# A change to a kernel

A Trainium2 kernel in Tile for eight cores. Each change is traced through the code before it is run; then its result is given, and at the end why.

## The inputs

From the reference program:

~~~python
kernel_name = 'mk_prb_d1_jaxref_r4_c99b77'
~~~

The reference program's inputs, by name, type and shape, before any split over the cores:

~~~text
L0_attn_hidden_states: bfloat16 [4, 2048, 256]
L0_attn_Wq: bfloat16 [256, 256]
L0_attn_bq: bfloat16 [256]
L0_attn_Wk: bfloat16 [256, 256]
L0_attn_bk: bfloat16 [256]
L0_attn_Wv: bfloat16 [256, 256]
L0_attn_bv: bfloat16 [256]
L0_attn_Wo: bfloat16 [256, 256]
L0_attn_bo: bfloat16 [256]
L0_ffn_wg: bfloat16 [256, 16]
L0_ffn_bg: bfloat16 [16]
L0_ffn_w1: bfloat16 [16, 256, 64]
L0_ffn_b1: bfloat16 [16, 64]
L0_ffn_w2: bfloat16 [16, 64, 256]
L0_ffn_b2: bfloat16 [16, 256]
L0_ffn_gamma: bfloat16 [256]
L0_ffn_beta: bfloat16 [256]
~~~

## The kernel

This version passes the check below.

~~~python
import numpy as np
import ml_dtypes
import concourse.bass as bass
from concourse import mybir
BF = mybir.dt.bfloat16
F32 = mybir.dt.float32
F32R = mybir.dt.float32r
I32 = mybir.dt.int32
A = mybir.ActivationFunctionType
OP = mybir.AluOpType
AX = mybir.AxisListType
ET = mybir.EngineType
ALPHA = 3.6
L_LO, L_HI = 1e-30, 1e30
QBS = [(0, 512, range(4)), (512, 256, range(4)), (768, 256, (0, 1)), (768, 128, (2, 3)), (896, 128, (2, 3))]
WIDTH = 1536
def input_shard_spec():
    return {"L0_attn_hidden_states": (("core_a", "core_b"), None, None)}
def _table():
    r = np.arange(128)
    ident = np.eye(128)
    blk = (r[:, None] // 32 == r[None, :] // 32)
    cmask = (r[None, :] == 32 * (r[:, None] // 32) + 16)
    g16 = (r[:, None] % 16 == r[None, :] % 16)
    tri = r[:, None] < r[None, :]
    col16 = (r % 32 == 16)[:, None]
    return np.concatenate([ident, blk, cmask, col16, g16, tri], axis=1).astype(ml_dtypes.bfloat16)
def kernel(tc, ins, outs):
    from contextlib import ExitStack
    with ExitStack() as st:
        st.enter_context(tc.manual_schedule(engines={ET.PE, ET.Activation, ET.DVE, ET.Pool}))
        _body(tc, ins, outs, st)
def _body(tc, ins, outs, st):
    from contextlib import ExitStack
    nc = tc.nc
    names = ["hidden_states", "Wq", "bq", "Wk", "bk", "Wv", "bv", "Wo", "bo"]
    x, Wq, bq, Wk, bk, Wv, bv, Wo, bo = [ins["L0_attn_" + n] for n in names]
    wg, bg, w1, b1, w2, b2, gamma, beta = [
        ins["L0_ffn_" + n] for n in ["wg", "bg", "w1", "b1", "w2", "b2", "gamma", "beta"]]
    out = outs[0]
    GROUPS = [list(range(8))]
    V, S, G, P, Y = nc.vector, nc.scalar, nc.gpsimd, nc.tensor, nc.sync
    tab = nc.inline_tensor(_table(), name="const_tab")
    halves = nc.inline_tensor(np.repeat(np.arange(8) % 2, 128).reshape(8, 128, 1).astype(np.float32), name="half_tab")
    cp = st.enter_context(tc.tile_pool(name="const", bufs=1))
    pm = st.enter_context(tc.psum_pool(name="pm", bufs=1, reuse_waits="tile"))
    qtmp = st.enter_context(tc.tile_pool(name="qtmp", bufs=2, reuse_waits="tile"))
    ph = st.enter_context(tc.tile_pool(name="phase", bufs=1, reuse_waits="tile"))
    pre = ExitStack()
    wp = pre.enter_context(tc.tile_pool(name="wp", bufs=1))
    cols = [0]
    def mm(o, l, r, start, stop, **k):
        cols[0] += r.free_size() * r.partition_size() // 128
        P.matmul(o, lhsT=l, rhs=r, start=start, stop=stop, **k)
    def tr(o, i, idn):
        cols[0] += 128
        P.transpose(o, i, idn)
    pid = nc.sync.partition_id()
    half = nc.sync.snap(pid % 2)
    other = nc.sync.snap(1 - half)
    x_sb = cp.tile([128, 2, 8, 256], BF, name="x_sb")
    xs = x_sb[:].rearrange("p o t d -> p (o t) d")
    xv = x.rearrange("b (h p t) d -> (b h) p t d", h=2, p=128)
    def xload(o, t0):
        hv = half if o == 0 else other
        Y.dma_start(out=x_sb[:, o, t0:t0 + 4], in_=xv[bass.ds(hv, 1)][:, :, t0:t0 + 4, :].rearrange("o p t d -> p (o t) d"))
    consts = cp.tile([128, 641], BF, name="consts")
    wn = {nm: (cp if nm == "o" else wp).tile([128, 2, 256], BF, name="wn_" + nm) for nm in "kqvo"}
    def wload(nm, w, eng):
        eng.dma_start(out=wn[nm][:], in_=w.rearrange("(c p) d -> p c d", p=128))
    w1_bf = wp.tile([128, 2, 16, 64], BF, name="w1_bf")
    S.dma_start(out=consts[:, 0:385], in_=tab[:, 0:385])
    xload(0, 0)
    wload("k", Wk, S)
    wload("q", Wq, S)
    xload(0, 4)
    rows = wp.tile([1, 512], BF, name="rows")
    Y.dma_start(out=rows[:, 0:256], in_=bq.rearrange("(o n) -> o n", o=1))
    wload("v", Wv, Y)
    b1_row = wp.tile([1, 1024], BF, name="b1_row")
    for c in range(2):
        Y.dma_start(out=w1_bf[:, c], in_=w1[:, c * 128:(c + 1) * 128, :].rearrange("e p f -> p e f"))
    xload(1, 0)
    xload(1, 4)
    Y.dma_start(out=b1_row[:], in_=b1.rearrange("(o e) f -> o (e f)", o=1))
    wload("o", Wo, Y)
    Y.dma_start(out=consts[:, 385:641], in_=tab[:, 385:641])
    h_sb = cp.tile([128, 1], F32, name="h_sb")
    Y.dma_start(out=h_sb[:], in_=halves[bass.ds(pid, 1)].rearrange("o p k -> p (o k)"))
    wg_sb = cp.tile([128, 2, 16], BF, name="wg_sb")
    Y.dma_start(out=wg_sb[:], in_=wg.rearrange("(c p) e -> p c e", p=128))
    bv_row = cp.tile([1, 256], BF, name="bv_row")
    Y.dma_start(out=bv_row[:], in_=bv.rearrange("(o n) -> o n", o=1))
    def bcast(ap1d, n, name):
        t = cp.tile([128, n], BF, name=name)
        Y.dma_start(out=t[:], in_=ap1d[:].partition_broadcast(128))
        return t
    bg_b = bcast(bg, 16, "bg_b")
    w2_sb = cp.tile([128, 8, 256], BF, name="w2_sb")
    Y.dma_start(out=w2_sb[:], in_=w2.rearrange("(c two) f d -> (two f) c d", two=2))
    b2_sb = cp.tile([16, 256], BF, name="b2_sb")
    Y.dma_start(out=b2_sb[:], in_=b2[:, :])
    bo_b = bcast(bo, 256, "bo_b")
    ga_b = bcast(gamma, 256, "ga_b")
    be_b = bcast(beta, 256, "be_b")
    ident, blk, cmask = consts[:, 0:128], consts[:, 128:256], consts[:, 256:384]
    g16, tri = consts[:, 385:513], consts[:, 513:641]
    WkT = cp.tile([128, 2, 4, 4, 32], F32R, name="WkT", tag="WkT")
    WqT = cp.tile([128, 2, 4, 4, 32], F32R, name="WqT", tag="WqT")
    WvT = cp.tile([128, 2, 256], F32R, name="WvT")
    WoT = cp.tile([128, 2, 256], BF, name="WoT")
    xn = cp.tile([128, 8, 256], F32R, name="xn")
    xnT = cp.tile([128, 2, 2048], F32R, name="xnT", tag="big")
    v_aug = cp.tile([128, 16, 16, 32], BF, name="v_aug")
    k_aug = [cp.tile([128, 2048], F32R, name=f"k_aug{g}") for g in range(4)]
    q_aug = [cp.tile([128, 1024], F32R, name=f"q_aug{g}") for g in range(4)]
    hT = cp.tile([128, 8, 1024], BF, name="hT")
    kap = cp.tile([128, 4], F32, name="kap")
    bd = cp.tile([128, 4, 128], BF, name="bd")
    cb = cp.tile([128, 4], F32, name="cb")
    bq_pad = cp.tile([128, 4], F32, name="bq_pad")
    b1_sb = cp.tile([128, 8], F32, name="b1_sb")
    col16 = cp.tile([128, 1], F32, name="col16")
    identr = cp.tile([128, 128], F32R, name="identr")
    identf = cp.tile([128, 128], F32, name="identf")
    st6 = cp.tile([128, 16, 6], F32, name="st6")
    mv = cp.tile([128, 16, 2], F32, name="mv")
    rstd = cp.tile([128, 16], F32, name="rstd")
    nmr = cp.tile([128, 16], F32, name="nmr")
    eps = cp.tile([128, 1], F32, name="eps")
    mhalf = cp.tile([128, 4], F32, name="mhalf")
    okall = cp.tile([128, 8, 16], F32, name="okall")
    V.memset(okall[:], 1.0)
    okl = cp.tile([128, 5], F32, name="okl")
    lcp = cp.tile([128, 8, 16], F32, name="lcp")
    w1_sb = wp.tile([128, 2, 1024], F32R, name="w1_sb")
    sq = wp.tile([128, 2, 2, 512], BF, name="sq")
    onec = wp.tile([128, 1], BF, name="onec")
    def misc(dt=F32, n=512):
        return pm.tile([128, n], dt, name="mi", tag="mi")
    def bank2():
        return pm.tile([128, 512], F32, name="av", tag="av")
    def kproj_mm(g, tch, ps):
        for c in range(2):
            mm(ps, WkT[:, c, g].rearrange("p h i -> p (h i)"), xnT[:, c, tch * 512:(tch + 1) * 512], c == 0, c == 1)
    def kproj_ev(g, tch, ps):
        V.tensor_scalar(k_aug[g][:, tch * 512:(tch + 1) * 512], ps, col16[:, 0:1], None, OP.add)
    def qproj_a(g, qh, ps):
        for c in range(2):
            mm(ps, WqT[:, c, g].rearrange("p h i -> p (h i)"), xnT[:, c, qh * 512:(qh + 1) * 512], c == 0, c == 1)
        qs = qproj_ev(g, ps)
        return qs, square(qs, G)
    def qproj_ev(g, ps):
        qs = qtmp.tile([128, 512], F32, name="qs")
        V.tensor_scalar(qs[:], ps, bq_pad[:, g:g + 1], 0.25, OP.add, OP.mult)
        return qs
    def square(qs, eng):
        q2 = qtmp.tile([128, 512], BF, name="q2")
        eng.tensor_tensor(q2[:], qs[:], qs[:], OP.mult)
        return q2
    def qproj_b(g, qh, qs, q2, cps):
        mm(cps, bd[:, g, :], q2[:], True, True)
        V.scalar_tensor_tensor(q_aug[g][:, qh * 512:(qh + 1) * 512], cps, cb[:, g:g + 1], qs[:], OP.add, OP.add)
    with tc.psum_pool(name="pp", bufs=3, reuse_waits="tile") as pp:
        def duo(dt=F32):
            return pp.tile([128, 1024 if dt != BF else 2048], dt, name="duo", tag="duo")
        V.memset(eps[:], 1e-5)
        warm = wp.tile([128, 1], F32, name="warm")
        S.activation(warm[:], eps[:], A.Sqrt)
        zero = wp.tile([128, 512], BF, name="zero")
        V.memset(zero[:], 0.0)
        V.memset(WkT[:].bitcast(F32), 0.0)
        V.memset(WqT[:].bitcast(F32), 0.0)
        V.memset(onec[:], 1.0)
        V.memset(mhalf[:], -0.5)
        phalf = wp.tile([128, 4], F32, name="phalf")
        V.memset(phalf[:], 0.5)
        bqp = wp.tile([1, 4, 4, 32], BF, name="bqp")
        V.memset(bqp[:], 0.0)
        G.memset(v_aug[:, 0:2, :, 16:32], 1.0)
        G.memset(sq[:], 0.0)
        V.tensor_copy(identr[:], ident)
        V.tensor_copy(col16[:], consts[:, 384:385])
        def warmup(n, ps=None):
            ps = misc() if ps is None else ps
            for _ in range(n):
                mm(ps[:, 0:512], zero[:, 0:128], zero[:], True, True)
        def aggr(t):
            V.bn_aggr(mv[:, t, :], st6[:, t, :])
        def stats(t0, n):
            for t in range(t0, t0 + n):
                V.bn_stats(st6[:, t, :], xs[:, t, :])
                if t > t0:
                    aggr(t - 1)
            aggr(t0 + n - 1)
        def root_own(t0):
            S.activation(rstd[:, t0:t0 + 4], mv[:, t0:t0 + 4, 1], A.Sqrt, bias=eps[:, 0:1])
        def rn_other(t0):
            r4 = rstd[:, t0:t0 + 4]
            G.tensor_scalar(r4, mv[:, t0:t0 + 4, 1], 1e-5, None, OP.add)
            G.tensor_tensor(r4, r4, mhalf[:], OP.pow)
        def norm(eng, dst, t):
            if eng is S:
                S.activation(dst, xs[:, t, :], A.Identity, bias=nmr[:, t:t + 1], scale=rstd[:, t:t + 1])
            else:
                eng.tensor_scalar(dst, xs[:, t, :], mv[:, t, 0:1], rstd[:, t:t + 1], OP.subtract, OP.mult)
        def transp(t0, order):
            tps = [misc()[:].bitcast(F32R), bank2()[:].bitcast(F32R)]
            for j in order:
                for c in range(2):
                    tr(tps[c][:, j * 128:(j + 1) * 128], xn[:, t0 + j, c * 128:(c + 1) * 128], identr[:])
            return [(xnT[:, c, t0 * 128:t0 * 128 + 512], tps[c]) for c in range(2)]
        def wtrans(nm):
            ps = duo(BF)
            for dc in range(2):
                for fc in range(2):
                    tr(ps[:, dc * 256 + fc * 128:dc * 256 + (fc + 1) * 128], wn[nm][:, fc, dc * 128:(dc + 1) * 128], ident)
            src = ps[:, 0:512].rearrange("p (c f) -> p c f", c=2)
            if nm == "v":
                return WvT[:], src
            dst = (WkT if nm == "k" else WqT)[:].rearrange("p c g h i -> p c (g h) i")[:, :, :, 0:16]
            S.copy(dst, src.rearrange("p c (h i) -> p c h i", i=16))
        def expert_mm(ps, c8, qh):
            for c in range(2):
                mm(ps[:, qh * 512:(qh + 1) * 512], w1_sb[:, c, c8 * 128:(c8 + 1) * 128],
                   xnT[:, c, qh * 512:(qh + 1) * 512], c == 0, c == 1)
        def gelu(ps, c8):
            S.activation(hT[:, c8, :], ps[:], A.Gelu, bias=b1_sb[:, c8:c8 + 1])
        def expert_in(c8):
            ps = duo()
            for qh in range(2):
                expert_mm(ps, c8, qh)
            gelu(ps, c8)
        warmup(4)
        wtrans("k")
        wtrans("q")
        warmup(3)
        wv_copy = wtrans("v")
        for i, w in enumerate((WkT, WqT)):
            wv_ = w[:].rearrange("p c g h i -> p c (g h) i")[:, :, :, 0:16]
            G.tensor_tensor(sq[:, i].rearrange("p c (h i) -> p c h i", i=32)[:, :, :, 0:16], wv_, wv_, OP.mult)
        stats(0, 4)
        root_own(0)
        V.bn_stats(st6[:, 4, :], xs[:, 4, :])
        V.tensor_copy(bqp[:, :, :, 0:16], rows[:, 0:256].rearrange("o (g h i) -> o g h i", g=4, h=4))
        V.reciprocal(rstd[:, 0:4], rstd[:, 0:4])
        aggr(4)
        V.scalar_tensor_tensor(nmr[:, 0:4], mv[:, 0:4, 0], -1.0, rstd[:, 0:4], OP.mult, OP.mult)
        for c in range(2):
            G.tensor_copy(w1_sb[:, c], w1_bf[:, c].rearrange("p e f -> p (e f)"))
        norm(S, xn[:, 0], 0)
        norm(V, xn[:, 2], 2)
        norm(V, xn[:, 3], 3)
        norm(S, xn[:, 1], 1)
        S.copy(*wv_copy)
        warmup(3)
        kps = duo()
        for i in range(2):
            for g in range(4):
                for c in range(2):
                    mm(kps[:, i * 4 + g:i * 4 + g + 1], sq[:, i, c, g * 128:(g + 1) * 128], onec[:], c == 0, c == 1)
        for g in range(4):
            mm(kps[:, 16 + g:17 + g], bqp[:, g].rearrange("o h i -> o (h i)"), onec[0:1, :], True, True)
        warmup(3)
        halves_ = transp(0, (0, 2, 3, 1))
        stats(5, 3)
        root_own(4)
        for half_ in halves_:
            S.copy(*half_)
        S.activation(warm[:], eps[:], A.Gelu)
        t1 = wp.tile([128, 4], F32, name="t1")
        t2 = wp.tile([128, 4], BF, name="t2")
        V.tensor_copy(kap[:], kps[:, 0:4])
        V.tensor_copy(bq_pad[:], kps[:, 16:20])
        V.tensor_tensor(t1[:], bq_pad[:], bq_pad[:], OP.mult)
        V.reciprocal(rstd[:, 4:8], rstd[:, 4:8])
        norm(V, xn[:, 4], 4)
        norm(G, xn[:, 7], 7)
        V.tensor_tensor(t1[:], t1[:], kps[:, 4:8], OP.add)
        for t in range(5, 7):
            norm(V, xn[:, t], t)
        V.scalar_tensor_tensor(nmr[:, 4:8], mv[:, 4:8, 0], -1.0, rstd[:, 4:8], OP.mult, OP.mult)
        V.scalar_tensor_tensor(t2[:], t1[:], 0.0625, kap[:], OP.mult, OP.mult)
        vm, qk = duo(), duo()
        mps = vm[:, 512:1024]
        warmup(2, vm)
        qps = qk[:, 0:512]
        for c in range(2):
            mm(qps, WqT[:, c, 0].rearrange("p h i -> p (h i)"), xnT[:, c, 0:512], c == 0, c == 1)
        halves_ = transp(4, (0, 1, 3, 2))
        mm(mps[:, 0:4], blk, t2[:], True, True)
        for c8 in range(8):
            mm(mps[:, 8 + c8:9 + c8], b1_row[:, c8 * 128:(c8 + 1) * 128], onec[0:1, :], True, True)
        e0 = duo()
        expert_mm(e0, 0, 0)
        S.copy(*halves_[0])
        V.tensor_copy(*halves_[1])
        expert_mm(e0, 0, 1)
        V.tensor_copy(b1_sb[:], mps[:, 8:16])
        mu = wp.tile([128, 4], F32, name="mu")
        V.tensor_scalar(mu[:], mps[:, 0:4], 1e-12, None, OP.max)
        G.tensor_tensor(mu[:], mu[:], phalf[:], OP.pow)
        gelu(e0, 0)
        expert_in(1)
        qs = qproj_ev(0, qps)
        q2 = square(qs, V)
        expert_in(2)
        rmu = wp.tile([128, 4], F32, name="rmu")
        V.reciprocal(rmu[:], mu[:])
        V.tensor_scalar(cb[:], mu[:], col16[:, 0:1], -0.5 * ALPHA, OP.mult, OP.mult)
        V.scalar_tensor_tensor(rmu[:], rmu[:], -0.5 * ALPHA, kap[:], OP.mult, OP.mult)
        for g in range(4):
            V.tensor_scalar(bd[:, g, :], cmask, rmu[:, g:g + 1], None, OP.mult)
        xo = ph.tile([128, 8, 256], F32R, name="xo", tag="base")
        stats(8, 4)
        rn_other(8)
        for c8 in range(3, 8):
            expert_in(c8)
        ps = misc()
        qproj_b(0, 0, qs, q2, ps[:])
        ps = duo()[:, 0:512]
        kproj_mm(0, 0, ps)
        kproj_ev(0, 0, ps)
        for t0, vps in ((0, bank2()), (2, misc())):
            for j in range(2):
                for c in range(2):
                    mm(vps[:, j * 256:(j + 1) * 256], xnT[:, c, (t0 + j) * 128:(t0 + j + 1) * 128], WvT[:, c, :], c == 0, c == 1)
            V.tensor_copy(v_aug[:, t0:t0 + 2, :, 0:16], vps[:].rearrange("p (t h i) -> p t h i", t=2, i=16))
        for t in range(2, 16, 2):
            G.memset(v_aug[:, t:t + 2, :, 16:32], 1.0)
        G.tensor_copy(identf[:], ident)
    pre.close()
    pS = st.enter_context(tc.psum_pool(name="pS", bufs=2, reuse_waits="tile"))
    prb = st.enter_context(tc.tile_pool(name="prb", bufs=4, reuse_waits="tile"))
    osb = st.enter_context(tc.tile_pool(name="osb", bufs=2, reuse_waits="tile"))
    lp = st.enter_context(tc.tile_pool(name="late", bufs=1, reuse_waits="tile"))
    base = ph.tile([128, 8, 256], F32, name="base", tag="base")
    send = lp.tile([128, 8 * 256 + 16], BF, name="send")
    onq = lp.tile([128, 8, 256], BF, name="onq")
    G.memset(onq[:], 0.0)
    maskT = ph.tile([16, 1024], BF, name="maskT")
    def pack(qbs):
        banks = []
        for bi, (q0, w, gs) in enumerate(qbs):
            r = 512 // w
            for g in gs:
                for k0 in range(0, 16, r):
                    for h in range(4):
                        banks.append([(bi, g, k0 + j, h, j * w, w, q0) for j in range(r)])
        chunks = []
        for i in range(0, len(banks), WIDTH // 512):
            part_ = banks[i:i + WIDTH // 512]
            ch = [(u[:4] + (512 * n + u[4],) + u[5:], u[4]) for n, b_ in enumerate(part_) for u in b_]
            ch.sort(key=lambda e: (e[0][0], e[0][1], e[1]))
            chunks.append(([e[0] for e in ch], 512 * len(part_)))
        return chunks
    def normalise(q0, w, g, o):
        nt, t0 = w // 128, q0 // 128
        ps = misc(F32R)
        for t in range(nt):
            tr(ps[:, t * 128:(t + 1) * 128], o[:, t * 128:(t + 1) * 128], identr[:])
        pv = ps[:, 0:w].rearrange("p (t h i) -> p t h i", t=nt, h=4).bitcast(F32)
        lv = lcp[:, t0:t0 + nt, 4 * g:4 * g + 4]
        rl = osb.tile([128, 4, 4], F32, name="rl")
        V.tensor_scalar(lv, pv[:, :, :, 16], 1e-35, None, OP.max)
        V.reciprocal(rl[:, 0:nt], lv)
        dst = onq[:, t0:t0 + nt, g * 64:(g + 1) * 64].rearrange("p t (h i) -> p t h i", h=4)
        V.tensor_tensor(dst, pv[:, :, :, 0:16], rl[:, 0:nt].unsqueeze(3).to_broadcast([128, nt, 4, 16]), OP.mult)
        if q0 + w < 1024 or g < 3:
            within(okall[:, t0:t0 + nt, 4 * g:4 * g + 4], lv)
    def within(ok, lv):
        V.tensor_scalar(ok, lv, L_HI, None, OP.is_le)
        V.scalar_tensor_tensor(ok, lv, L_LO, ok, OP.is_ge, OP.mult)
    def attention(qbs, lanes, done):
        chunks = pack(qbs)
        av, left = {}, {}
        hist = []
        urgent, held, heavy = [], [], [False]
        quads = {}
        def collect(ch, p):
            for (bi, g, kt, h, c, w, q0) in ch[0]:
                quads.setdefault((bi, g, kt), []).append((h, p, c, w))
        def avs(i, drain=False):
            summed = 0
            for key in sorted(k for k in quads if len(quads[k]) == 4):
                bi, g, kt = key
                if (bi, g) not in av:
                    av[bi, g] = pm.tile([128, 512], F32, name="av", tag="av")
                    left[bi, g] = 16
                first, last = left[bi, g] == 16, left[bi, g] == 1
                for h, p, c, w in sorted(quads.pop(key), key=lambda e: e[0]):
                    mm(av[bi, g][32 * h:32 * h + 32, 0:w], v_aug[:, kt, 4 * g + h, :], p[:, c:c + w],
                       first, last, tile_position=(0, 32 * h))
                left[bi, g] -= 1
                summed += 1
                if last:
                    o = osb.tile([128, 512], F32R, name="o")
                    V.tensor_copy(o[:, 0:w], av[bi, g][:, 0:w])
                    urgent.append((i, bi, g, o))
                    if not drain:
                        state["quads"] = summed
                        return True
            state["quads"] = summed
        def step(i):
            if held:
                if next(held[0]) != "hold":
                    held.pop()
                return
            if urgent and urgent[0][0] < i:
                _, bi, g, o = urgent.pop(0)
                q0, w, _ = qbs[bi]
                normalise(q0, w, g, o)
                done(bi, g)
                return
            if i <= 20 or not (lanes[1] or lanes[0]):
                order = (0, 1)
            elif i % 2 and lanes[0]:
                order = (0, 1)
            elif state["heavy"]:
                order = () if i % 4 else (1,)
            else:
                order = (1, 0)
            for ln in order:
                while lanes[ln]:
                    try:
                        if next(lanes[ln][0]) == "hold":
                            held.append(lanes[ln][0])
                        return
                    except StopIteration:
                        lanes[ln].pop(0)
        spare = 0
        for i, ch in enumerate(chunks):
            s = pS.tile([128, WIDTH], F32, name="s")
            for n in (min(spare, 512), spare - 512):
                if n > 0:
                    mm(s[:, 0:n], w2_sb[:, 0, 0:128], w2_sb[:, 0:2].rearrange("p c d -> p (c d)")[:, 0:n], True, True)
            for (bi, g, kt, h, c, w, q0) in ch[0]:
                mm(s[:, c:c + w], k_aug[g][32 * h:32 * h + 32, kt * 128:(kt + 1) * 128],
                   q_aug[g][32 * h:32 * h + 32, q0:q0 + w], True, True, tile_position=(32 * h, 0))
            p = prb.tile([128, WIDTH], BF, name="p")
            S.activation(p[:, :ch[1]], s[:, :ch[1]], A.Exp)
            hist.append((ch, p))
            if len(hist) > 2:
                collect(*hist.pop(0))
            waits = avs(i)
            if i == 0 and lanes[0]:
                fill_v(4, bank2())
                continue
            if i == 1 and lanes[0]:
                step(i)
                fill_v(6, bank2())
                continue
            c0 = cols[0]
            step(i)
            heavy[0] = cols[0] - c0 >= 800
            spare = max(0, ((1024 if waits else 768) if i < 150 else 704) - cols[0] + c0)
        while hist:
            collect(*hist.pop(0))
        avs(len(chunks), True)
        while urgent or any(lanes):
            step(len(chunks) + 1)
    def fill_v(t0, ps=None):
        ps = misc() if ps is None else ps
        for j in range(2):
            for c in range(2):
                mm(ps[:, j * 256:(j + 1) * 256], xnT[:, c, (t0 + j) * 128:(t0 + j + 1) * 128], WvT[:, c, :], c == 0, c == 1)
        V.tensor_copy(v_aug[:, t0:t0 + 2, :, 0:16], ps[:].rearrange("p (t h i) -> p t h i", t=2, i=16))
    def fill_k(tch):
        ps = misc()
        kproj_mm(0, tch, ps[:])
        kproj_ev(0, tch, ps[:])
    def fill_x(t0, c):
        ps = misc(F32R)
        for j in range(4):
            tr(ps[:, j * 128:(j + 1) * 128], xo[:, t0 - 8 + j, c * 128:(c + 1) * 128], identr[:])
        V.tensor_copy(xnT[:, c, t0 * 128:t0 * 128 + 512], ps[:])
    def rest():
        def idle():
            pass
        query = prep_q(1, 0)
        def late():
            for t in range(8, 12):
                norm(V, xo[:, t - 8], t)
        def last():
            stats(12, 4)
            rn_other(12)
            for t in range(12, 16):
                norm(G, xo[:, t - 8], t)
            G.tensor_tensor(nmr[:, 8:16], mv[:, 8:16, 0], rstd[:, 8:16], OP.mult)
            G.tensor_scalar(nmr[:, 8:16], nmr[:, 8:16], -1.0, None, OP.mult)
        for f, *a in [(fill_k, 1), (late,), (last,), (fill_x, 8, 0), (fill_x, 8, 1), (idle,), (fill_k, 2), (idle,), (fill_v, 8),
                      (fill_x, 12, 0), (fill_x, 12, 1), (fill_k, 3), (fill_v, 10), (idle,), (next, query), (fill_v, 12),
                      (prep_k1,), (next, query), (fill_v, 14), (idle,)]:
            f(*a)
            yield
    def prep_k1():
        next(state["keys 1"])
    def prep_k(g):
        for tch in range(4):
            ps = misc()
            kproj_mm(g, tch, ps[:])
            kproj_ev(g, tch, ps[:])
            yield
    def prep_q(g, qh):
        ps = misc()
        qs, q2 = qproj_a(g, qh, ps[:])
        yield
        ps = misc()
        qproj_b(g, qh, qs, q2, ps[:])
        yield
    state = {"heavy": True}
    def gate():
        xT = ph.tile([128, 2, 2048], BF, name="xT", tag="base")
        for hf in range(2):
            for c in range(2):
                ps = misc(BF, 1024)
                for j in range(8):
                    tr(ps[:, j * 128:(j + 1) * 128], xs[:, hf * 8 + j, c * 128:(c + 1) * 128], ident)
                V.tensor_copy(xT[:, c, hf * 1024:(hf + 1) * 1024], ps[:])
                yield
        state["heavy"] = False
        lg = lp.tile([128, 16, 16], F32, name="lg")
        ps = misc()
        for t in range(16):
            for c in range(2):
                mm(ps[:, t * 16:(t + 1) * 16], xT[:, c, t * 128:(t + 1) * 128], wg_sb[:, c, :], c == 0, c == 1)
        ones = lp.tile([128, 128], BF, name="ones")
        V.memset(ones[:], 1.0)
        cs = lp.tile([128, 16], F32, name="cs")
        b3 = lambda a: a.unsqueeze(2).to_broadcast([128, 16, 16])
        e3 = lambda a: a.unsqueeze(1).to_broadcast([128, 16, 16])
        V.tensor_tensor(lg[:], ps[:, 0:256].rearrange("p (t e) -> p t e", e=16), b3(rstd[:]), OP.mult)
        yield
        ps = misc()
        for c in range(2):
            mm(ps[:, 0:16], ones[:], wg_sb[:, c, :], c == 0, c == 1)
        V.tensor_copy(cs[:], ps[:, 0:16])
        ex = lp.tile([128, 16, 16], F32, name="ex")
        V.tensor_tensor(ex[:], b3(nmr[:]), e3(cs[:]), OP.mult)
        yield
        V.tensor_tensor(lg[:], lg[:], ex[:], OP.add)
        V.tensor_tensor(lg[:], lg[:], e3(bg_b[:]), OP.add)
        m1 = lp.tile([128, 16], F32, name="m1")
        V.tensor_reduce(m1[:], lg[:], AX.X, OP.max)
        V.tensor_tensor(lg[:], lg[:], b3(m1[:]), OP.subtract)
        yield
        S.activation(ex[:], lg[:], A.Exp)
        yield
        V.tensor_reduce(m1[:], ex[:], AX.X, OP.add)
        V.reciprocal(m1[:], m1[:])
        V.tensor_tensor(ex[:], ex[:], b3(m1[:]), OP.mult)
        yield
        V.tensor_reduce(m1[:], ex[:], AX.X, OP.max)
        V.tensor_tensor(lg[:], ex[:], b3(m1[:]), OP.is_ge)
        yield
        V.scalar_tensor_tensor(lg[:], lg[:], -4.0, ex[:], OP.mult, OP.add)
        V.tensor_reduce(m1[:], lg[:], AX.X, OP.max)
        yield
        V.tensor_scalar(m1[:], m1[:], 0.0, None, OP.max)
        V.tensor_tensor(lg[:], ex[:], b3(m1[:]), OP.is_ge)
        V.tensor_tensor(ex[:], ex[:], lg[:], OP.mult)
        yield
        allm = cp.tile([128, 8, 128], F32, name="allm")
        mine = lp.tile([128, 128], F32, name="mine")
        V.tensor_copy(mine[:], ex[:, 0:8, :].rearrange("p t e -> p (t e)"))
        with tc.collective(replica_groups=GROUPS, shared_outs=[allm[:]], sems=1) as cc:
            inc = cc.remote_dma_broadcast_einops(allm[:], mine[:], remote_sem=cc.sems[0], repeat="R p f -> S p R f")
            cc.wait_inc(cc.sems[0], inc, acquire=[allm[:]])
        state["ex"], state["allm"] = ex, allm
        yield
    def denominators():
        allm, ex = state["allm"], state["ex"]
        dn = lp.tile([128, 2, 128], F32, name="dn")
        for par in range(2):
            V.tensor_tensor(dn[:, par], allm[:, par], allm[:, par + 2], OP.add)
            V.tensor_tensor(dn[:, par], dn[:, par], allm[:, par + 4], OP.add)
            V.tensor_tensor(dn[:, par], dn[:, par], allm[:, par + 6], OP.add)
            yield
        V.tensor_scalar(dn[:], dn[:], 1e-6, None, OP.add)
        V.reciprocal(dn[:, 0], dn[:, 0])
        yield
        V.reciprocal(dn[:, 1], dn[:, 1])
        h1 = lp.tile([128, 1], F32, name="h1")
        V.tensor_scalar(h1[:], h_sb[:], -1.0, 1.0, OP.mult, OP.add)
        yield
        rd = lp.tile([128, 2, 128], F32, name="rd")
        V.tensor_scalar(rd[:, 0], dn[:, 0], h1[:, 0:1], None, OP.mult)
        V.scalar_tensor_tensor(rd[:, 0], dn[:, 1], h_sb[:, 0:1], rd[:, 0], OP.mult, OP.add)
        V.tensor_scalar(rd[:, 1], dn[:, 1], h1[:, 0:1], None, OP.mult)
        V.scalar_tensor_tensor(rd[:, 1], dn[:, 0], h_sb[:, 0:1], rd[:, 1], OP.mult, OP.add)
        exf = ex[:].rearrange("p (o t) e -> p o (t e)", o=2)
        V.scalar_tensor_tensor(rd[:], exf, 4.0, rd[:], OP.mult, OP.mult)
        state["rd"] = rd
        yield
    def select():
        rd = state["rd"]
        RT = lp.tile([128, 256], F32, name="RT")
        ps = misc()
        for o in range(2):
            tr(ps[:, o * 128:(o + 1) * 128], rd[:, o], identf[:])
        V.tensor_copy(RT[:], ps[:, 0:256])
        cand = lp.tile([128, 1], I32, name="cand")
        V.memset(cand[:], 1 << 30)
        cnt = lp.tile([128, 1], BF, name="cnt")
        kb = lp.tile([128, 1], I32, name="kb")
        junk = lp.tile([128, 256], BF, name="junk")
        for bit in range(30, -1, -1):
            V.tensor_scalar(junk[:], RT[:], cand[:].bitcast(F32)[:, 0:1], None, OP.is_ge, OP.add, accum_out=cnt[:])
            yield
            ps = misc()
            mm(ps[:, 0:1], g16, cnt[:], True, True)
            V.tensor_scalar(kb[:], ps[:, 0:1], 1023.5, float(1 << bit), OP.is_lt, OP.mult)
            V.scalar_tensor_tensor(cand[:], cand[:], (1 << bit) >> 1, kb[:], OP.bitwise_or, OP.bitwise_xor)
        T = cand
        Tf = T[:].bitcast(F32)[:, 0:1]
        gtT = lp.tile([128, 256], BF, name="gtT")
        eqT = lp.tile([128, 256], BF, name="eqT")
        cg = lp.tile([128, 1], F32, name="cg")
        ce = lp.tile([128, 1], F32, name="ce")
        V.tensor_scalar(gtT[:], RT[:], Tf, None, OP.is_gt, OP.add, accum_out=cg[:])
        V.tensor_scalar(eqT[:], RT[:], Tf, None, OP.is_equal)
        V.tensor_reduce(ce[:], eqT[:, 128:256], AX.X, OP.add)
        V.tensor_tensor(ce[:], ce[:], h_sb[:], OP.mult)
        yield
        bc = lp.tile([128, 2, 128], BF, name="bc")
        V.tensor_copy(bc[:, 0], cg[:].to_broadcast([128, 128]))
        V.tensor_copy(bc[:, 1], ce[:].to_broadcast([128, 128]))
        ge = lp.tile([128, 2, 8, 16], BF, name="ge")
        ps = misc(BF, 1024)
        tr(ps[:, 0:128], gtT[:, 0:128], ident)
        tr(ps[:, 128:256], eqT[:, 0:128], ident)
        V.tensor_copy(ge[:].rearrange("p a t e -> p (a t e)"), ps[:, 0:256])
        yield
        ps = misc()
        mm(ps[:, 0:16], bc[:, 0], g16[:, 0:16], True, False)
        mm(ps[:, 0:16], bc[:, 1], g16[:, 0:16], False, False)
        for t in range(8):
            mm(ps[:, 0:16], tri, ge[:, 1, t], False, t == 7)
        lim = lp.tile([128, 16], F32, name="lim")
        V.tensor_scalar(lim[:], ps[:, 0:16], -1.0, 1024.0, OP.mult, OP.add)
        cum = lp.tile([128, 8, 16], F32, name="cum")
        V.memset(cum[:, 0], 0.0)
        for t in range(7):
            V.tensor_tensor(cum[:, t + 1], cum[:, t], ge[:, 1, t], OP.add)
            if t == 3:
                yield
        yield
        V.tensor_tensor(cum[:], cum[:], lim[:].unsqueeze(1).to_broadcast([128, 8, 16]), OP.is_lt)
        V.tensor_tensor(cum[:], cum[:], ge[:, 1], OP.mult)
        mk = lp.tile([128, 8, 16], BF, name="mk")
        V.tensor_tensor(mk[:], cum[:], ge[:, 0], OP.add)
        yield
        ps = misc(BF, 1024)
        for t in range(8):
            tr(ps[0:16, t * 128:(t + 1) * 128], mk[:, t, :], ident)
        V.tensor_copy(maskT[:], ps[0:16, :])
        md = nc.dram_tensor("mask_rows", [16, 1024], BF)
        Y.dma_start(out=md[:, :], in_=maskT[:])
        mb = cp.tile([128, 8, 1024], BF, name="mb", tag="big")
        for two in range(2):
            src = md[:, :].rearrange("(c two) t -> two c t", two=2)[two]
            Y.dma_start(out=mb[two * 64:(two + 1) * 64], in_=src.partition_broadcast(64))
        state["mb"] = mb
        for _ in range(6):
            yield
    one1 = lp.tile([1, 1], BF, name="one1")
    G.memset(one1[:], 1.0)
    bo2 = lp.tile([128, 256], F32, name="bo2")
    def ffn():
        ps = misc(BF, 1024)
        for dc in range(2):
            for fc in range(2):
                tr(ps[:, dc * 256 + fc * 128:dc * 256 + (fc + 1) * 128], wn["o"][:, fc, dc * 128:(dc + 1) * 128], ident)
        V.tensor_copy(WoT[:], ps[:, 0:512].rearrange("p (c f) -> p c f", c=2))
        yield
        bvr = lp.tile([128, 2, 128], BF, name="bvr")
        ps = misc()
        for c in range(2):
            mm(ps[:, c:c + 1], bv_row[:, c * 128:(c + 1) * 128], one1[:], True, True)
        for c in range(2):
            V.tensor_copy(bvr[:, c], ps[:, c:c + 1].to_broadcast([128, 128]))
        yield
        ps = misc()
        for c in range(2):
            mm(ps[:, 0:256], bvr[:, c], WoT[:, c, :], c == 0, c == 1)
        V.tensor_tensor(bo2[:], ps[:, 0:256], bo_b[:], OP.add)
        V.tensor_tensor(bo2[:], bo2[:], be_b[:], OP.add)
        xr = [cp.tile([128, 4, 256], F32, name=f"xr{w}", tag=w) for w in ("WkT", "WqT")]
        for t in range(8):
            G.tensor_tensor(xr[t // 4][:, t % 4], xs[:, t, :], bo2[:], OP.add)
        yield
        mb = state["mb"]
        mv2 = lp.tile([128, 8, 2], F32, name="mv2")
        def mask(t):
            h = hT[:, :, t * 128:(t + 1) * 128]
            V.tensor_tensor(h, h, mb[:, :, t * 128:(t + 1) * 128], OP.mult)
        mask(0)
        yield
        for t in range(8):
            if state["quads"] < 2:
                yield
            ps = misc()
            for c8 in range(8):
                if c8 == 4:
                    if t < 7:
                        mask(t + 1)
                    yield "hold"
                mm(ps[:, 0:256], hT[:, c8, t * 128:(t + 1) * 128], w2_sb[:, c8, :], c8 == 0, False)
            mm(ps[:, 0:256], maskT[:, t * 128:(t + 1) * 128], b2_sb[:], False, True)
            V.tensor_tensor(base[:, t], ps[:, 0:256], xn[:, t, :], OP.add)
            s6 = osb.tile([128, 6], F32, name="s6")
            V.bn_stats(s6[:], base[:, t])
            V.bn_aggr(mv2[:, t], s6[:])
            yield
        ve = lp.tile([128, 8], F32, name="ve")
        V.tensor_scalar(ve[:], mv2[:, :, 1], 1e-5, None, OP.add)
        yi = lp.tile([128, 8], I32, name="yi")
        V.tensor_scalar(yi[:], ve[:].bitcast(I32), 1, None, OP.logical_shift_right)
        V.tensor_scalar(yi[:], yi[:], -1.0, float(0x5f3759df), OP.mult, OP.add)
        y = yi[:].bitcast(F32)
        tt = lp.tile([128, 8], F32, name="tt")
        yield
        for n in range(4):
            V.tensor_tensor(tt[:], y, y, OP.mult)
            V.tensor_tensor(tt[:], tt[:], ve[:], OP.mult)
            V.tensor_scalar(tt[:], tt[:], -0.5, 1.5, OP.mult, OP.add)
            V.tensor_tensor(y, y, tt[:], OP.mult)
            if n % 2:
                yield
        state["ln"] = mv2, y, xr
        yield
    def finish_base(t):
        mv2, y, xr = state["ln"]
        V.scalar_tensor_tensor(base[:, t], base[:, t], mv2[:, t, 0:1], ga_b[:], OP.subtract, OP.mult)
        V.scalar_tensor_tensor(base[:, t], base[:, t], y[:, t:t + 1], xr[t // 4][:, t % 4], OP.mult, OP.add)
    def project(t, src_add, dst, chunks, first=True):
        ps = misc(BF, 1024)
        onT = osb.tile([128, 256], BF, name="onT")
        lo, n = chunks[0][0], len(chunks)
        for c, _, _ in chunks:
            tr(ps[:, c * 128:(c + 1) * 128], onq[:, t, c * 128:(c + 1) * 128], ident)
        V.tensor_copy(onT[:, lo * 128:(lo + n) * 128], ps[:, lo * 128:(lo + n) * 128])
        if first:
            finish_base(t)
        yield
        ps = misc()
        for i, (c, r0, r1) in enumerate(chunks):
            mm(ps[:, 0:256], onT[r0:r1, c * 128:(c + 1) * 128], WoT[r0:r1, c, :], i == 0, i == n - 1)
        V.tensor_tensor(dst, ps[:, 0:256], src_add, OP.add)
        yield
    ov = out.rearrange("b (h p t) d -> p (b h) t d", h=2, p=128)
    ALL = [(0, 0, 128), (1, 0, 128)]
    FIRST3 = [(0, 0, 128), (1, 0, 64)]
    def exchange(t0, nt, every):
        n = nt * 256
        with tc.collective(replica_groups=GROUPS, shared_outs=[every], sems=1) as cc:
            inc = cc.remote_dma_broadcast_einops(every, send[:, t0 * 256:t0 * 256 + n], remote_sem=cc.sems[0], repeat="R p f -> S p R f")
            cc.wait_inc(cc.sems[0], inc, acquire=[every])
        if nt == 1:
            Y.dma_start(out=ov[:, :, t0, :], in_=every)
            return
        for r in range(8):
            Y.dma_start(out=ov[:, r, t0:t0 + nt, :], in_=every[:, r].rearrange("p (t d) -> p t d", d=256))
    def block_out(bi):
        q0, w, _ = QBS[bi]
        t0, nt = q0 // 128, w // 128
        for t in range(t0, t0 + nt):
            yield from project(t, base[:, t], send[:, t * 256:(t + 1) * 256], ALL)
        if bi == 0:
            every = cp.tile([128, 8, nt * 256], BF, name="every0", tag="big")[:]
        elif bi == 3:
            every = state["ev"][0]
        else:
            ev2 = cp.tile([128, 2, 8 * 512], BF, name="ev2", tag="big")
            state["ev"] = [ev2[:, 1, o:o + 2048].rearrange("p (r d) -> p r d", r=8) for o in (0, 2048)]
            every = ev2[:, 0].rearrange("p (r f) -> p r f", r=8)
        exchange(t0, nt, every)
        yield
    okone = lp.tile([128, 1], BF, name="okone")
    G.memset(okone[:], 1.0)
    not16 = lp.tile([128, 1], F32, name="not16")
    G.tensor_scalar(not16[:], col16[:], -1.0, 1.0, OP.mult, OP.add)
    part = lp.tile([128, 256], F32, name="part")
    def partial_out():
        V.tensor_reduce(okl[:, 4:5], okall[:].rearrange("p t h -> p (t h)"), AX.X, OP.min)
        yield from project(7, base[:, 7], part[:], FIRST3)
    okm = lp.tile([128, 1], F32, name="okm")
    def blend(a, b, at):
        for n, _ in enumerate(b):
            yield
            if n in at:
                next(a)
                yield
    def queries(qh, gs):
        a, b = [prep_q(g, qh) for g in gs]
        for it in (a, b, a, b):
            next(it)
            yield
    state["keys 1"] = prep_k(1)
    lead = [rest(), state["keys 1"]] + [blend(prep_q(g, 0), prep_k(g), (0, 2)) for g in (2, 3)] + [queries(1, (0, 1)), queries(1, (2, 3))]
    lanes = [lead, [gate(), denominators(), select(), ffn()]]
    def done(bi, g):
        if g == 3 and bi in (0, 1, 3):
            lanes[1].append(block_out(bi))
        if g == 2 and bi == 4:
            lanes[0].append(partial_out())
    attention(QBS, lanes, done)
    ps = pS.tile([128, WIDTH * 2], BF, name="s", tag="s")
    onT = osb.tile([128, 256], BF, name="onT")
    tr(ps[:, 0:128], onq[:, 7, 128:256], ident)
    within(okl[:, 0:4], lcp[:, 7, 12:16])
    V.tensor_copy(onT[:, 0:128], ps[:, 0:128])
    V.tensor_reduce(okm[:], okl[:], AX.X, OP.min)
    ps = pS.tile([128, WIDTH], F32, name="s", tag="s")
    mm(ps[:, 0:256], onT[64:128, 0:128], WoT[64:128, 1, :], True, True)
    V.tensor_tensor(send[:, 7 * 256:8 * 256], ps[:, 0:256], part[:], OP.add)
    oks = lp.tile([128, 8], F32, name="oks")
    every = state["ev"][1]
    HALF = [slice(0, 64), slice(64, 128)]
    with tc.collective(replica_groups=GROUPS, shared_outs=[every, oks[:]], sems=3) as cc:
        ok_inc = cc.remote_dma_broadcast_einops(oks[:].unsqueeze(2), okm[:], remote_sem=cc.sems[2], repeat="R p f -> S p R f")
        incs = [cc.remote_dma_broadcast_einops(every[hp], send[hp, 7 * 256:8 * 256], remote_sem=cc.sems[n], repeat="R p f -> S p R f")
                for n, hp in enumerate(HALF)]
        cc.wait_inc(cc.sems[2], ok_inc, acquire=[oks[:]])
        for n, hp in enumerate(HALF):
            cc.wait_inc(cc.sems[n], incs[n], acquire=[every[hp]])
    for hp in HALF:
        Y.dma_start(out=ov[hp, :, 7, :], in_=every[hp])
    okp = lp.tile([128, 1], BF, name="okp")
    V.tensor_reduce(okm[:], oks[:], AX.X, OP.min)
    V.tensor_copy(okp[:], okm[:])
    ps = misc()
    mm(ps[0:1, 0:1], okp[:], okone[:], True, True)
    bad = lp.tile([1, 1], I32, name="bad")
    V.tensor_scalar(bad[:], ps[0:1, 0:1], 127.5, None, OP.is_lt)
    flag = nc.values_load(bad[0:1, 0:1], min_val=0, max_val=1)
    with tc.If(flag > 0):
        for g in range(4):
            V.tensor_scalar(q_aug[g][:], q_aug[g][:], not16[:, 0:1], None, OP.mult)
        for g in range(4):
            for t in range(8):
                mx = osb.tile([128, 2, 4], F32, name="mx")
                for h in range(4):
                    for kh in range(2):
                        sp = pS.tile([128, WIDTH], F32, name="s", tag="s")
                        for k in range(2):
                            mm(sp[:, k * 512:(k + 1) * 512], q_aug[g][32 * h:32 * h + 32, t * 128:(t + 1) * 128],
                               k_aug[g][32 * h:32 * h + 32, kh * 1024 + k * 512:kh * 1024 + (k + 1) * 512], True, True,
                               tile_position=(32 * h, 0))
                        V.tensor_reduce(mx[:, kh, h:h + 1], sp[:, 0:1024], AX.X, OP.max)
                mneg = osb.tile([128, 4, 32], F32, name="mneg")
                V.memset(mneg[:], 0.0)
                V.tensor_tensor(mx[:, 0], mx[:, 0], mx[:, 1], OP.max)
                V.tensor_scalar(mneg[:, :, 16], mx[:, 0], -1.0, None, OP.mult)
                ps = misc()
                tr(ps[:, 0:128], mneg[:].rearrange("p h i -> p (h i)"), identf[:])
                qt = q_aug[g][:, t * 128:(t + 1) * 128]
                V.tensor_tensor(qt, qt, ps[:, 0:128], OP.add)
        attention(QBS, [[], []], lambda bi, g: None)
        for t in range(8):
            for _ in project(t, base[:, t], send[:, t * 256:(t + 1) * 256], ALL, False):
                pass
        for t in range(0, 8, 4):
            exchange(t, 4, cp.tile([128, 8, 1024], BF, name=f"again{t}", tag="big")[:])
~~~

## The check

Each version is built for the chip and then run in the instruction-level simulator with its race detector on. The run must end, and the outputs must be finite and agree with the reference within bounds. A version can fail by a data race, a semaphore race, a deadlock, NaN or inf, wrong values, a read of memory that it has not written, or a refusal by the build. The simulator fills memory that was never written with NaN and refuses most reads of bytes that still belong to an earlier tile. Tile gives a tile its slot at its first write; tiles of one tag take their slots in the order in which the code first writes them, while other ready work may be reordered; a deadlock over slots is found when the kernel is built.

## Change 1, to the kernel above

~~~diff
--- before.py
+++ after.py
@@ -375,7 +375,7 @@
         chunks = pack(qbs)
         av, left = {}, {}
         hist = []
-        urgent, held, heavy = [], [], [False]
+        urgent, held, heavy, rested = [], [], [False], [0]
         quads = {}
         def collect(ch, p):
             for (bi, g, kt, h, c, w, q0) in ch[0]:
@@ -411,6 +411,9 @@
                 q0, w, _ = qbs[bi]
                 normalise(q0, w, g, o)
                 done(bi, g)
+                rested[0] = i + 1 if 20 < i < 84 else 0
+                return
+            if rested[0] == i:
                 return
             if i <= 20 or not (lanes[1] or lanes[0]):
                 order = (0, 1)
@@ -420,6 +423,8 @@
                 order = () if i % 4 else (1,)
             else:
                 order = (1, 0)
+            if state["heavy"] and order == (1,):
+                rested[0] = i + 1
             for ln in order:
                 while lanes[ln]:
                     try:
~~~

### Trace

1. Hunks in order.
   - Hunk 1 adds a Python list `rested = [0]` in `attention`.
   - Hunk 2: after a `normalise`/`done` step, `rested[0] = i + 1 if 20 < i < 84 else 0`, and a new early `return` if `rested[0] == i`.
   - Hunk 3: `if state["heavy"] and order == (1,)`, then `rested[0] = i + 1`.
   - No tile, tag, bank, semaphore or shape changes. Only the step at which lane work is emitted moves, which touches the writes of `k_aug`, `q_aug` and the gate.

2. Does the new return fire early by accident? `rested[0]` starts at 0, and i = 0 takes `fill_v(4, bank2())` and `continue`, so `step(0)` is never called. For i <= 20 the order is (0, 1), so hunk 3 cannot fire. Steps 1 to 20 are unchanged.

3. Could the closing `while urgent or any(lanes)` spin? It calls `step(len(chunks) + 1)`. QBS gives 256 + 128 + 64 + 32 + 32 = 512 banks, hence 171 chunks and `step(172)`. `rested[0]` reaches 172 only if set at i = 171 under heavy, or by an urgent step below 84. `gate` clears heavy far earlier, so no spin arises.

4. Deadlines come from `pack`. For block 0, w = 512 and r = 1, so each group has 16 * 4 = 64 banks, three to a chunk.
   - g1 starts at bank 64, in chunk 21.
   - g2 starts at bank 128, in chunk 42 (banks 126, 127, 128).
   - g3 starts at bank 192, in chunk 64.
   - Score matmuls of chunk i are emitted before `step(i)`. Chunk 42 therefore needs `k_aug[2][:, 0:128]` and `q_aug[2][:, 0:512]` written by step 41.

5. Lane 0 supply: `rest()` has 20 entries, used at i = 1..20, the last being `(idle,)`. Entry 17 `(prep_k1,)` takes tch 0 of the keys of g1, and the two `(next, query)` entries give `q_aug[1]`. Then come keys 1 with tch 1, 2 and 3, then `blend(prep_q(2, 0), prep_k(2), (0, 2))`. That blend yields K0, QA, K1, K2, QB, K3. `q_aug[2]` is written only in `qproj_b`, which is QB, the fifth of these.

6. When does the first urgent step come? `hist` pops when it exceeds two, so chunk 21, holding bank 63 (the last of g0), is collected at i = 23. `avs(23)` appends `urgent` with 23, and `urgent[0][0] < i` holds first at i = 24.

7. The passing schedule, as a baseline: 21 tch 1, 23 tch 2, 24 normalise, 25 tch 3, 27 K0, 29 QA, 31 K1, 33 K2, 35 QB, 37 K3. QB at 35 precedes chunk 42 by seven chunks.

8. The changed schedule.
   - 21: tch 1. 22: order (). 23: tch 2.
   - 24: normalise, `rested` = 25. 25: returns. 26: order (). 27: tch 3.
   - 28: order (1,), gate 1, `rested` = 29. 29: returns. 30: order ().
   - 31: K0. 32: gate 2. 33: returns. 35: QA.
   - 36: gate 3. 37: returns. 39: K1.
   - 40: gate 4, `rested` = 41. 41: returns.
   
   Heavy stays true throughout, because `state["heavy"] = False` sits after the fourth `yield`, so the fifth gate step (44) reaches it.

9. Do the g1 keys still arrive? tch 1 (step 21) is needed at bank 80, chunk 26; tch 2 (23) at bank 96, chunk 32; tch 3 (27) at bank 112, chunk 37. All three are in time.

10. Does QB arrive by step 41? Only K0, QA and K1 have been emitted. QA produces `qs` and `q2`, not `q_aug[2]`. Chunk 42 then emits `mm(s[:, c:c + w], k_aug[g][...], q_aug[g][32 * h:32 * h + 32, q0:q0 + w], ...)` with g = 2, h = 0, q0 = 0. No earlier line writes any byte of `q_aug[2]`: its only writer is the `V.scalar_tensor_tensor` in `qproj_b`, and no memset covers it. Ordering follows the emitted accesses, so a later write cannot serve this earlier read.

11. Could something else emit QB earlier? Even slots at i%4 == 2 have order (), and those at i%4 == 0 have order (1,) and advance only lane 1. `held` is set only by `ffn`, which is far off. Nothing fills the gap.

12. Weighing: the miss follows from Python-level emission order, so it is certain on every schedule. The first fault is the read of unwritten `q_aug[2]` at chunk 42. NaN in the scores would only be its consequence. No added instruction or space cost competes with it. The forecast is a failure by a read of memory that was never written.

Verdict before the run: it reads memory that it has not written, or goes out of bounds (chance of passing: 3 in 100).

### Result

The version read memory that it had not written, or went out of bounds.

~~~text
concourse.bass_interp.WorkerFailure: Worker process crashed during simulation: 1 (exit code 1), 2 (exit code 1), 3 (exit code 1), 4 (exit code 1), 5 (exit code 1), 6 (exit code 1), 7 (exit code 1), 8 (exit code 1)
Worker 1 raised RuntimeError: Attempt to read data for sbuf tensor q_aug2_167 (id: 37) accessed memory that's uninitialized
(The other workers' errors are in this exception's `raised`, and on stderr.)
~~~

## Trying a fix

Step 10 found this fault: `q_aug2_167` in worker 1's message is `q_aug[2]`, read at chunk 42 before QB. A repair must return lane 0 the odd steps the rests take; the idle `i % 4 == 2` steps can supply them, with both rests kept.

~~~diff
--- before.py
+++ after.py
@@ -421,5 +421,5 @@
                 order = (0, 1)
             elif state["heavy"]:
-                order = () if i % 4 else (1,)
+                order = (0,) if i % 4 else (1,)
             else:
                 order = (1, 0)
~~~

K0, QA, K1, K2 and QB of group 2 now fall at steps 26, 27, 30, 31 and 34, before chunk 42; QB of group 3 falls at 47, before chunk 64. Lane 0 ends at 65, before chunk 85 and before `mb` takes the slot of `xnT`. Lane 1 loses only a few steps, and `ffn` should still end well before `partial_out`. The remaining risk is an unseen ordering fault among the shifted steps. Chance of passing: 92 in 100.

The patched version passed the check.

The pass confirms that letting lane 0 also use the idle `i % 4 == 2` heavy steps closes the fault with both rests kept. No run shows what either rest does alone, and the patched version was not run on a chip. The patch cures the fault. It gives up those idle steps. "must return lane 0 the odd steps" is too strong: two more lane 0 steps by 41 bring QB.

## Why change 1 failed

Tile derives its read and write dependencies from the accesses in the order in which the code emits them, so a later write cannot serve an earlier read. The deadline is therefore the code's own. Before the change, lane 0 advanced on every odd step from 21 to 37, which kept the write seven chunks ahead of its reader.

A chip would likely be harmed (not run): the code gives the matmul leftover bytes as queries.

The trace in hindsight. The forecast was right, by the real cause: steps 8 and 10 decide it, and they hold but for a side claim in step 10.

These side claims are false. Step 1, "Only the step at which lane work is emitted moves": an empty step leaves `cols[0]` unchanged, so `spare` rises and the next chunk gets filler `mm` calls into `s` (chunk 26 after the blank step 25), which the score matmuls then overwrite. Step 2, "`step(0)` is never called": the fallback `attention(QBS, [[], []], ...)` has empty `lanes[0]`, so it calls `step(0)`, which returns harmlessly. Step 3, "or by an urgent step below 84": such a step sets `rested[0]` to at most 84, never 172, and the loop ends at i = 170. Step 10, "its only writer", and step 5, "is written only in `qproj_b`": the `tc.If` block also writes `q_aug`, but after the first attention.

The result bears out step 11: nothing emitted the write earlier.

To carry over. When a change skips or delays steps of a Python emission schedule like this one, recount which step emits the first write of each part of a tile and compare it with the chunk that first reads that part.
